# A change to a kernel

A Trainium2 kernel in raw Bass. Each change is traced through the code before it is run; then its result is given, and at the end why.

## The inputs

From the reference program:

~~~python
kernel_name = 'mk_seq_postln_d2_jaxref_r8_99f123'
~~~

The reference program's inputs, by name, type and shape:

~~~text
L0_attn_x: float32 [8, 256, 128]
L0_attn_W_dkv: float32 [128, 32]
L0_attn_W_uk: float32 [32, 512]
L0_attn_W_uv: float32 [32, 512]
L0_attn_W_dq: float32 [128, 64]
L0_attn_W_uq: float32 [64, 512]
L0_attn_W_qr: float32 [64, 256]
L0_attn_W_kr: float32 [128, 32]
L0_attn_W_out: float32 [512, 128]
L0_attn_idx_wq: float32 [128, 256]
L0_attn_idx_wk: float32 [128, 64]
L0_attn_idx_w: float32 [4]
L0_attn_raw_delta: float32 [16]
L0_ffn_Wr: float32 [128, 8]
L0_ffn_br: float32 [8]
L0_ffn_W1: float32 [8, 128, 512]
L0_ffn_W2: float32 [8, 512, 128]
L1_attn_A: float32 [128, 16, 16]
L1_attn_Bp: float32 [128, 16]
L1_attn_Cp: float32 [128, 16]
L1_attn_Dp: float32 [128]
L1_attn_Wg: float32 [128, 128]
L1_attn_bg: float32 [128]
L1_attn_gamma: float32 [128]
L1_attn_beta: float32 [128]
L1_ffn_enc_W: float32 [128, 256]
L1_ffn_enc_b: float32 [256]
L1_ffn_s2c_W: float32 [256, 64]
L1_ffn_s2c_b: float32 [64]
L1_ffn_rW1: float32 [64, 64]
L1_ffn_rb1: float32 [64]
L1_ffn_rW2: float32 [64, 8]
L1_ffn_rb2: float32 [8]
L1_ffn_We1: float32 [8, 64, 128]
L1_ffn_be1: float32 [8, 128]
L1_ffn_We2: float32 [8, 128, 64]
L1_ffn_be2: float32 [8, 64]
L1_ffn_c2s_W: float32 [64, 256]
L1_ffn_c2s_b: float32 [256]
L1_ffn_dec_W: float32 [256, 128]
L1_ffn_dec_b: float32 [128]
L1_ffn_ln_g: float32 [128]
L1_ffn_ln_b: float32 [128]
~~~

## The kernel

This version passes the check below. Parts that the changes do not touch are left out, as marked.

~~~python
from contextlib import ExitStack
import numpy as np
import concourse.bass as bass
from concourse import mybir
F32 = mybir.dt.float32
BF16 = mybir.dt.bfloat16
U32 = mybir.dt.uint32
I32 = mybir.dt.int32
ALU = mybir.AluOpType
ACT = mybir.ActivationFunctionType
AX = mybir.AxisListType.X
B, L, D = 8, 256, 128
# ... lines 13 to 21 left out
    def up(self):
        self.n += 1
        return self.sem
def constants():
    cols, at = [], {}
    def put(name, a):
        a = np.asarray(a, np.float32).reshape(128, -1)
        start = sum(c.shape[1] for c in cols)
        cols.append(a)
        at[name] = (start, start + a.shape[1])
    p = np.arange(128)
# ... lines 33 to 39 stand in the diff
    t = np.arange(L)
    ang = [(t.astype(np.float32)[:, None] * theta[None]).astype(np.float32),
           ((t + np.maximum(t - 63, 0)).astype(np.float32)[:, None] * theta[None]).astype(np.float32)]
    tab = np.stack([np.stack([np.cos(a.astype(np.float64)), np.sin(a.astype(np.float64))], 1) for a in ang], 1)
    put("rope", tab.reshape(2, 128, 4, 16).transpose(1, 0, 2, 3))
# ... lines 45 to 47 left out
    put("h1", np.concatenate([c, c, z, s, s, z]))
    put("h2", np.concatenate([-s, -s, z, c, c, z]))
    put("h3", np.concatenate([z, z + 1, z, z]))
    s192 = np.arange(192)
    put("im1", np.where(s192[None] <= p[:, None] + 64, 0.0, -BIG))
    put("im0", np.where(np.arange(64)[None] <= p[:, None] % 64, 0.0, -BIG))
    put("t128", np.broadcast_to(128 * np.arange(16), (128, 16)))
    put("iotat", np.broadcast_to(np.arange(NT + 7), (128, NT + 7)))
    put("eps", np.full((128, 1), 1e-5))
    put("mpi", np.full((128, 1), -np.pi))
    j, h, tt = p // 32, (p // 4) % 8, p % 4
    for r in range(4):
        for t0 in ([192 + 16 * r] + ([64 + 16 * r] if r < 2 else [])):
            tok = t0 + 4 * j + tt
            s0 = (t0 // 64 - 1) * 64
# ... lines 63 to 65 left out
            near = (col[None] // 32 == tt[:, None]) & (col[None] % 32 < tok[:, None] - 63)
            m = np.concatenate([ok, near], 1)
            if t0 < 96:
# ... lines 69 to 80 left out
STEPS = [(b, r) for b in range(B) for r in range(16)]
NSTEP = len(STEPS)
FAR = {}
for _k, (_b, _r) in enumerate(STEPS):
    if _r >= 4:
        FAR[_k] = len(FAR)
# ... lines 87 to 95 left out
    both = []
    for n in range(max(len(side), len(main))):
        both += side[n:n + 1] + main[n:n + 1]
    before = both + [("keep", 0), ("parts", 0), ("parts", 1)]
    after = [("vw", 0), ("vw", 1), ("rotv", 1, 0), ("rotv", 1, 1)] + top_pieces(1) + [("keep", 1)]
# ... lines 101 to 103 left out
def later_pieces():
    out = [("ki",), ("qi",)] + top_pieces(2) + top_pieces(0) + [("keep", 0), ("cq",), ("kv",)]
    out += [("q", i) for i in range(4)] + [("abs",), ("exp",), ("soft",), ("parts", 0), ("parts", 1), ("kt",)] + 3 * [("rest",)]
    out += [("kl",), ("rotg", 0), ("rotv", 1, 0), ("rotv", 1, 1), ("turn", 0, 0), ("turn", 0, 1)] + top_pieces(1)
    out += [("keep", 1), ("rotg", 2), ("turn", 1, 0), ("turn", 1, 1), ("rotv", 3, 0), ("rotv", 3, 1)]
    return out + [("turn", 2, 0), ("turn", 2, 1), ("turn", 3, 0), ("turn", 3, 1)]
def pieces_by_step():
    out = {k: [] for k in range(-1, NSTEP + LAST + 8)}
    before, after = first_pieces()
# ... lines 113 to 116 left out
        at = max(32 * (p - 1) + 10, len(after) // 2 + 1)
# ... lines 118 to 120 left out
        at = 32 * p + 40
# ... lines 122 to 126 left out
PIECES = pieces_by_step()
TURNS = max(k for k in PIECES if PIECES[k]) + 1
def raised(counts, n):
    out = {}
    for k in PIECES:
        for p, x in PIECES[k]:
            for i in range(counts(x)):
                n += 1
                out[p, x, i] = n
# ... lines 136 to 142 stand in the diff
    return 4 + (PE_AT[p, x, i] - 1) % 2
# ... lines 144 to 155 stand in the diff
    return (128 if far else 96), far, future
SLOTS = {"OH": 3, "Gs": 4, "Vg": 5, "P": 4, "PT": 3}
def attention_memory(nc, ctx, m, idxd):
    def sb(name, shape, dt=F32):
        return ctx.enter_context(nc.sbuf_tensor(name, shape, dt))
    m.idxd = idxd
    m.WP = WP = sb("WP", [128, PACK_COLS])
    def w(name, rows=slice(0, 128)):
        return WP[rows, PACK_AT[name][0]:PACK_AT[name][1]]
# ... lines 165 to 171 left out
    m.QT = sb("QT", [128, 2, NH * 512])
# ... lines 173 to 177 left out
    m.qa, m.qb = sb("qa", [128, NH, 2, 16]), sb("qbuf", [128, NH, 2, 16])
    m.ka, m.kb = sb("ka", [128, 2, 2, 16]), sb("kb", [128, 2, 2, 16])
    m.Kt, m.Kf = sb("Kt", [128, 4, 128]), sb("Kf", [128, 2, 128])
    m.RL, m.I1, m.V8 = sb("RL", [128, 4, 192]), sb("I1", [128, 3, 192]), sb("V8", [128, 3, 32])
# ... lines 182 to 187 stand in the diff
    m.Gs, m.Vg = sb("Gs", [128, SLOTS["Gs"], 512]), sb("Vg", [128, SLOTS["Vg"], 4, 32])
    m.P, m.mx = sb("P", [128, SLOTS["P"], 288]), sb("mx", [128, SLOTS["P"], 4])
    m.PT, m.SM = sb("PT", [128, SLOTS["PT"], 384]), sb("SUMS", [128, 3, 4])
    m.OS, m.pcT = sb("OSUM", [128, 2, 4, 32]), sb("pcT", [128, 2, 2, 128])
    m.turned = sb("turned", [8, 512])
def sp_attention(sp, s, m, a, f0, x, const):
# ... lines 194 to 206 left out
    sp.wait_ge(s["zero"], 1)
    for k in range(0, TILES * 128, 512):
        w = min(512, TILES * 128 - k)
        sp.dma_start(zv[:, k:k + w], m.zero[:, 0:w]).then_inc(s["g_z"], 16)
    sp.dma_start(m.X0[:, :, :], x.rearrange("b (h p) d -> p (b h) d", p=128)).then_inc(s["g_xtok"], 16)
    for b in range(B):
        p, o = b // 2, b % 2
        sp.wait_ge(s["prep_dve"], DVE_AT[p, ("top", o, 3), 0])
# ... lines 215 to 217 left out
        if b >= 2:
            sp.wait_ge(s["oh"], FAR[STEP_OF[b - 2, 15]] + 1)
        sp.dma_start(m.BC[:, o, :], m.idxd[b, :].partition_broadcast(128)).then_inc(s[f"g_b{o}"], 16)
def pe_attention(pe, s, m, bank):
    ident = m.ident
    freed = {}
    def take(at):
        if at in freed:
            pe.wait_ge(*freed[at])
    def piece(p, x):
        xs = slice(512 * p, 512 * p + 512)
        what = x[0]
# ... lines 230 to 237 left out
        if what == "ki":
            pe.wait_ge(s["g_wi"], 16)
            pe.wait_ge(s[f"g_x{p}"], 16)
            pe.matmul(fill()[:, :], m.Wi[:, 0:128], m.XT[:, xs], start=True, stop=True).then_inc(s["prep_pe"], 1)
            freed[prep_bank(p, x)] = by_act(p, x)
        elif what == "qi":
            for g in range(2):
                pe.matmul(fill(g)[:, :], m.Wi[:, 128 + 128 * g:256 + 128 * g], m.XT[:, xs], start=True, stop=True).then_inc(s["prep_pe"], 1)
                freed[prep_bank(p, x, g)] = by_act(p, x) if g else by_dve(p, x)
        elif what == "mm":
# ... lines 248 to 250 left out
            if k == 2:
                pe.wait_ge(*by_dve(p, ("qi",)))
                pe.wait_ge(*by_act(p, ("qi",)))
            for f in range(2):
                bk, r = fill(f), slice(64 * f, 64 * f + 64)
                for g in range(2):
                    for o, b in rows_of:
                        tq = 256 * b + half
                        t = pe.matmul(bk[o:o + half, g * width:g * width + width], m.qiT[r, g, tq:tq + half],
                                      m.kiT[r, 256 * b:256 * b + width], start=True, stop=True)
                t.then_inc(s["prep_pe"], 1)
                freed[prep_bank(p, x, f)] = by_act(p, x, f)
        elif what == "cq":
            pe.wait_ge(s["g_w"], 16)
            pe.wait_ge(s[f"g_x{p}"], 16)
            pe.matmul(fill()[0:64, :], m.Wp[:, 0:64], m.XT[:, xs], start=True, stop=True).then_inc(s["prep_pe"], 1)
            freed[prep_bank(p, x)] = by_dve(p, x)
        elif what == "kv":
# ... lines 269 to 275 left out
            t.then_inc(s["prep_pe"], 1)
            freed[prep_bank(p, x)] = by_act(p, x, 1)
        elif what == "q":
# ... lines 279 to 281 left out
            pe.matmul(fill()[:, :], m.cqT[:, 128 * i:128 * i + 128], m.Wq2, start=True, stop=True).then_inc(s["prep_pe"], 1)
            freed[prep_bank(p, x)] = by_dve(p, x)
        elif what == "kl":
            pe.wait_ge(s["kt"], p + 1)
# ... lines 286 to 288 left out
            t.then_inc(s["prep_pe"], 1)
# ... lines 290 to 293 left out
            t.then_inc(s["prep_pe"], 1)
            freed[prep_bank(p, x, 1)] = by_act(p, x, 1)
        elif what == "turn":
            i, f = x[1:]
            if f == 0:
                pe.wait_ge(*by_dve(p, ("rotv", i, 1) if (p, ("rotv", i, 1), 0) in DVE_AT else ("q", i)))
                pe.wait_ge(s["rotg"], 4 * p + i + 1)
# ... lines 301 to 303 left out
            t.then_inc(s["prep_pe"], 1)
            freed[prep_bank(p, x)] = by_act(p, x)
        elif what == "vw":
# ... lines 307 to 312 left out
            t.then_inc(s["prep_pe"], 1)
            freed[prep_bank(p, x)] = by_dve(p, x)
        elif what == "out":
# ... lines 316 to 321 left out
            t.then_inc(s["prep_pe"], 1)
            freed[prep_bank(p, x)] = s["y"], p + 1
        elif what == "xt":
# ... lines 325 to 327 left out
            for i in range(4):
                t = pe.transpose(bk[:, 128 * i:128 * i + 128], m.X0[:, 4 * p + i, :], ident)
            t.then_inc(s["prep_pe"], 1)
            freed[prep_bank(p, x)] = s["xt"], p + 1
        elif what == "route":
# ... lines 333 to 335 left out
            pe.matmul(fill()[0:8, :], m.Wr[:, :], m.XT[:, xs], start=True, stop=True).then_inc(s["prep_pe"], 1)
            freed[prep_bank(p, x)] = by_dve(p, x)
        elif what == "logit":
            pe.wait_ge(*by_dve(p, ("route",)))
            bk = fill()
            for i in range(4):
                t = pe.transpose(bk[:, 8 * i:8 * i + 8], m.turned[:, 128 * i:128 * i + 128], ident[0:8, 0:8])
            t.then_inc(s["prep_pe"], 1)
            freed[prep_bank(p, x)] = s["logit"], p + 1
    def gather(k):
        b, r = STEPS[k]
        t0, o, q = 16 * r, b % 2, (b // 2) % 2
        if k not in FAR:
            return
# ... lines 350 to 362 stand in the diff
            t = pe.matmul(bk[:, :], part, one, start=(n == 0), stop=(n == len(terms) - 1))
        t.then_inc(s["gath"], 1)
        freed[at] = s["gs"], f + 1
    def score(k):
        b, r = STEPS[k]
        t0, o, q, p = 16 * r, b % 2, (b // 2) % 2, b // 2
        tq = 256 * o + t0
        near, far, future = spans(r)
        s0 = 256 * o + max(t0 // 64 - 1, 0) * 64
        if r % 8 == 0:
            if r == 0 and o == 0:
                pe.wait_ge(s["prep_act"], ACT_AT[p, ("kl",), 1])
            pe.wait_ge(s["prep_act"], ACT_AT[p, ("turn", 2 * o + r // 8, 1), 0])
        at = RING["score", k]
        bk = bank[at]
# ... lines 378 to 393 stand in the diff
            return
        at = RING["turn", k]
        bk = bank[at]
        take(at)
        if x in FAR:
            f = FAR[x]
# ... lines 400 to 406 stand in the diff
            Py = m.P[:, y % SLOTS["P"], :]
            pe.wait_ge(s["exp"], y + 1)
            t = pe.transpose(bk[0:near, 0:128], Py[:, 0:near], ident)
            if far:
# ... lines 411 to 419 stand in the diff
        near, far, future = spans(r)
        i = r // 4
        v = m.CK[0:near, q, 2 * o, :] if i < 2 else m.CM[:, q, o, :] if i == 2 else m.CK[:, q, 2 * o + 1, :]
        c0 = 32 * (r % 4)
        bk, PTk = bank[6 + chunk % 2], m.PT[:, k % SLOTS["PT"], :]
# ... lines 425 to 439 stand in the diff
    def heads(k):
        if k % 4 != 3:
            return
        chunk = k // 4
        pe.wait_ge(s["os"], chunk + 1)
        at = RING["heads", k]
        take(at)
        turned = ident.rearrange("p (j h x t) -> p x h j t", j=4, h=2, x=4)
        for n in range(4):
            for y in range(4):
                t = pe.matmul(bank[at][32 * y:32 * y + 32, 32 * n:32 * n + 32], m.OS[:, chunk % 2, n, :],
                              turned[:, y, :, :, :], start=True, stop=True)
        t.then_inc(s["hd"], 1)
        freed[at] = s["pct"], chunk + 1
    pe.wait_ge(s["g_w"], 16)
    for f in range(2):
        r = slice(64 * f, 64 * f + 64)
        for k in range(4):
            t = pe.matmul(bank[4 + f][0:64, 32 * k:32 * k + 32], m.WuqT[r, k, :], m.WukT[r, k, :], start=True, stop=True)
        t.then_inc(s["prep_pe"], 1)
        freed[4 + f] = s["prep_dve"], f + 1
# ... lines 461 to 475 stand in the diff
    def piece(p, x):
        q = p % 2
        what = x[0]
        def filled(i=0):
            act.wait_ge(s["prep_pe"], PE_AT[p, x, i])
            return bank[prep_bank(p, x, i)]
        if what == "ki":
            act.activation(m.kiT[:, :], filled()[:, :], ACT.Copy).then_inc(s["prep_act"], 1)
        elif what == "qi":
            act.activation(m.qiT[:, 1, :], filled(1)[:, :], ACT.Copy).then_inc(s["prep_act"], 1)
        elif what == "mm":
# ... lines 487 to 489 left out
            for f in range(2):
                bk = filled(f)
                if f == 0 and other[0] >= 0:
                    act.wait_ge(s["prep_dve"], DVE_AT[other[0], ("sum", other[1], 1), 0])
                act.activation(m.RL[:, f:4:2, 0:width], bk[:, 0:2 * width].rearrange("p (h s) -> p h s", h=2),
                               ACT.Relu).then_inc(s["prep_act"], 1)
        elif what == "kv":
            bk = filled()
            kv = bk[:, 0:256].rearrange("p (i f) -> p i f", i=4)
            if p >= 2:
                act.wait_ge(s["val"], 32 * (p - 1))
            act.activation(m.CM[:, q, :, :], bk[:, 256:320].rearrange("p (o f) -> p o f", o=2), ACT.Copy)
            act.activation(m.CK[:, q, :, :], kv[:, :, 0:32], ACT.Copy).then_inc(s["prep_act"], 1)
            if p:
                act.wait_ge(s["prep_dve"], DVE_AT[p - 1, ("rotv", 3, 1), 0])
                act.wait_ge(s["rotg"], 4 * p)
            act.activation(m.M[:, :, 0:32], kv[:, :, 32:64], ACT.Copy).then_inc(s["prep_act"], 1)
        elif what == "q":
            i = x[1]
            act.activation(m.M[:, i, 32:288], filled()[:, 256:512], ACT.Copy).then_inc(s["prep_act"], 1)
        elif what == "abs":
            act.wait_ge(s["prep_act"], ACT_AT[p, ("q", 3), 0])
            if p:
                act.wait_ge(s["prep_dve"], DVE_AT[p - 1, ("soft",), 0])
            act.activation(m.AB[:, :, :], m.M[:, :, :], ACT.Abs).then_inc(s["prep_act"], 1)
        elif what == "exp":
            act.wait_ge(s["prep_act"], ACT_AT[p, ("abs",), 0])
            act.activation(m.AB[:, :, :], m.AB[:, :, :], ACT.Exp, scale=-1.0).then_inc(s["prep_act"], 1)
# ... lines 518 to 523 stand in the diff
        elif what == "turn":
            i, f = x[1:]
            dst = m.QT[:, q, :].rearrange("p (g h t) -> p h g t", h=NH, t=4)[:, 4 * f:4 * f + 4, 32 * i:32 * i + 32, :]
            act.activation(dst, filled()[:, :].rearrange("p (h g t) -> p h g t", h=4, t=4), ACT.Copy).then_inc(s["prep_act"], 1)
        elif what == "norm":
# ... lines 529 to 531 left out
        elif what == "xt":
            act.activation(m.XT[:, 512 * p:512 * p + 512], filled()[:, :], ACT.Copy).then_inc(s["xt"], 1)
    def heads(k):
        if k % 4 != 3:
            return
        chunk, r = k // 4, STEPS[k][1]
        f, g = r // 8, (r // 4) % 2
        act.wait_ge(s["hd"], chunk + 1)
        act.activation(m.pcT[:, f, :, 64 * g:64 * g + 64].rearrange("p h (s t) -> p h s t", t=16),
                       bank[RING["heads", k]][:, 0:128].rearrange("p (s h t) -> p h s t", s=4, h=2), ACT.Copy).then_inc(s["pct"], 1)
    def turn(k):
        x, y = k - 3, k - 5
        if ("turn", k) not in RING:
            return
        bk = bank[RING["turn", k]]
        if 0 <= y < NSTEP:
# ... lines 548 to 560 stand in the diff
        width = near + (128 if far else 0) + (32 if future else 0)
        Pk = m.P[:, k % SLOTS["P"], 0:width]
        act.wait_ge(s["mx"], k + 1)
        act.activation(Pk, Pk if far else bank[RING["score", k]][:, 0:width], ACT.Exp, scale=SCALE, bias=m.mx[:, k % SLOTS["P"], 1:2],
                       accum_out=m.SM[:, (k // 4) % 3, k % 4:k % 4 + 1]).then_inc(s["exp"], 1)
    act.wait_ge(s["g_w"], 16)
    act.activation(m.RD, m.RD, ACT.Exp, scale=-1.0).then_inc(s["rd"], 1)
    act.wait_ge(s["angle"], 1)
    act.wait_ge(s["g_c0"], 16)
    act.activation(m.sd[:, :], m.RD, ACT.Sin, scale=float(np.float32(2 * np.pi)), bias=m.c("mpi")).then_inc(s["rd"], 1)
    act.activation(m.cd[:, :], m.RD, ACT.Sin, scale=float(np.float32(np.pi))).then_inc(s["rd"], 1)
# ... lines 572 to 579 stand in the diff
        for p, x in PIECES[k]:
            piece(p, x)
def dve_attention(v, s, m, bank, dv):
    c = m.c
    def piece(p, x):
        q = p % 2
        what = x[0]
        def filled():
            v.wait_ge(s["prep_pe"], PE_AT[p, x, 0])
            return bank[prep_bank(p, x)]
        M, KG = m.M, m.KG
        if what == "qi":
            v.tensor_copy(m.qiT[:, 0, :], filled()[:, :]).then_inc(s["prep_dve"], 1)
        elif what == "sum":
# ... lines 594 to 596 left out
            if half == 0:
# ... lines 598 to 600 left out
                v.wait_ge(s["prep_act"], ACT_AT[p, ("mm", k), 1])
            for h in (0, 1) if half == 0 else (2, 3):
# ... lines 603 to 606 left out
                t.then_inc(s["prep_dve"] if h == 3 else dv.up(), 1)
        elif what == "top":
# ... lines 609 to 611 left out
            if r == 0:
                v.wait_ge(s["prep_dve"], DVE_AT[p, ("sum", k, 1), 0])
# ... lines 614 to 620 left out
            else:
# ... lines 622 to 625 left out
                v.tensor_copy(m.IXb[:, k, :], m.IX[:, k, :]).then_inc(s["prep_dve"], 1)
        elif what == "cq":
            v.tensor_copy(m.cqT[:, :], filled()[0:64, :]).then_inc(s["prep_dve"], 1)
        elif what == "q":
            i = x[1]
            v.wait_ge(s["prep_act"], ACT_AT[p, x, 0])
            v.tensor_copy(m.Qtok[:, i, :, 32:64], filled()[:, 0:256].rearrange("p (h f) -> p h f", h=NH)).then_inc(s["prep_dve"], 1)
        elif what == "soft":
            v.wait_ge(s["prep_act"], ACT_AT[p, ("soft",), 0])
            v.scalar_tensor_tensor(out=M[:, :, :], in0=M[:, :, :], scalar=0.0, in1=m.AB[:, :, :], op0=ALU.max, op1=ALU.add).then_inc(s["prep_dve"], 1)
        elif what == "parts":
# ... lines 637 to 642 left out
            if x[1] == 0:
                v.wait_ge(s["prep_dve"], DVE_AT[p, ("soft",), 0])
                v.tensor_copy(m.SRC[:, :, 0:32], M[:, :, 0:32]).then_inc(dv.up(), 1)
                v.wait_ge(s["src"], p + 1)
                v.wait_ge(dv.sem, dv.n)
                if p >= 2:
                    v.wait_ge(s["gath"], FAR[STEP_OF[2 * p - 3, 15]] + 1)
# ... lines 650 to 652 left out
            else:
# ... lines 654 to 661 left out
                v.tensor_copy(m.KS[64:128, q, :, :], KG[0:64, q, :, 1, :]).then_inc(s["prep_dve"], 1)
        elif what == "rotv":
# ... lines 664 to 666 left out
            if half == 0:
                cs, sn = [m.RT[:, i % 2, 0, f, :].unsqueeze(1).unsqueeze(1).to_broadcast([128, NH, 2, 16]) for f in range(2)]
                v.wait_ge(s["prep_dve"], DVE_AT[p, ("soft",), 0])
# ... lines 670 to 673 left out
            else:
# ... lines 675 to 678 left out
                v.tensor_tensor(Q[:, i, :, 80:96], xb[:, :, 1, :], xa[:, :, 0, :], ALU.subtract).then_inc(s["prep_dve"], 1)
        elif what == "vw":
# ... lines 681 to 686 left out
            t.then_inc(s["prep_dve"], 1)
# ... lines 688 to 698 left out
        elif what == "route":
            v.tensor_scalar(m.turned[:, :], filled()[0:8, :], m.br[:, :], None, ALU.add).then_inc(s["prep_dve"], 1)
        elif what == "logit":
            v.tensor_copy(m.logit[:, 4 * p:4 * p + 4, :], filled()[:, 0:32].rearrange("p (i e) -> p i e", e=8)).then_inc(s["logit"], 1)
    def one_hot(k):
        b, r = STEPS[k]
        if k not in FAR:
# ... lines 706 to 719 stand in the diff
            return
        f = FAR[k]
        v.wait_ge(s["gath"], f + 1)
        v.tensor_tensor(m.Gs[:, f % SLOTS["Gs"], :].rearrange("p (t k) -> p t k", k=32), bank[RING["gather", k]][:, :].rearrange("p (t k) -> p t k", k=32),
                        m.GT[:, :].unsqueeze(1).to_broadcast([128, 16, 32]), ALU.mult).then_inc(s["gs"], 1)
    def score(k):
        r = STEPS[k][1]
        near, far, future = spans(r)
        width = near + (128 if far else 0) + (32 if future else 0)
        bk, mx = bank[RING["score", k]], m.mx[:, k % SLOTS["P"], :]
        if far and k == 4:
            v.wait_ge(s["g_c1"], 16)
        v.wait_ge(s["score"], k + 1)
        if far:
            v.tensor_tensor_reduce(out=m.P[:, k % SLOTS["P"], 0:width], in0=bk[:, 0:width], in1=c(f"mask{16 * r if future else r % 4}"),
                                   scale=1.0, scalar=LOW, op0=ALU.add, op1=ALU.max, accum_out=mx[:, 0:1]).then_inc(dv.up(), 1)
        else:
            v.tensor_reduce(mx[:, 0:1], bk[:, 0:width], AX, ALU.max).then_inc(dv.up(), 1)
        v.wait_ge(dv.sem, dv.n)
        v.tensor_scalar(mx[:, 1:2], mx[:, 0:1], -SCALE, None, ALU.mult).then_inc(s["mx"], 1)
    def divide(k):
# ... lines 741 to 744 left out
        v.wait_ge(s["exp"], k + 1)
        v.reciprocal(sums, sums).then_inc(dv.up(), 1)
        v.wait_ge(dv.sem, dv.n)
        v.wait_ge(s["val"], k + 1)
# ... lines 749 to 776 left out
    for f in range(2):
        v.wait_ge(s["prep_pe"], f + 1)
        v.tensor_copy(m.Wq2[:, 0:256].rearrange("p (k f c) -> p f k c", f=2, c=32)[:, f, :, :],
                      bank[4 + f][0:64, 0:128].rearrange("p (k c) -> p k c", c=32)).then_inc(s["prep_dve"], 1)
    for p, x in PIECES[-1]:
        piece(p, x)
    for k in range(TURNS):
        if k < NSTEP:
# ... lines 785 to 794 stand in the diff
    gp = Tally(s["pool"])
    def rotate(p, i):
        mq = m.M[:, i, 32:288].rearrange("p (h f j) -> p h f j", h=NH, f=2)
        xa, xb, Q = m.pa, m.pb, m.Qtok
        if p and i == 0:
            g.wait_ge(s["prep_pe"], PE_AT[p - 1, ("turn", 3, 1), 0])
        g.wait_ge(s["prep_dve"], DVE_AT[p, ("soft",), 0])
        for k in (1,) if (p == 0 or i % 2) else (0, 1):
            at = 96 if k else 0
            cs, sn = [m.RT[:, i % 2, k, f, :].unsqueeze(1).unsqueeze(1).to_broadcast([128, NH, 2, 16]) for f in range(2)]
            g.tensor_tensor(xa[:, :, :, :], mq, cs, ALU.mult).then_inc(gp.up(), 1)
            g.tensor_tensor(xb[:, :, :, :], mq, sn, ALU.mult).then_inc(gp.up(), 1)
            g.wait_ge(gp.sem, gp.n)
            g.tensor_tensor(Q[:, i, :, at:at + 16], xa[:, :, 0, :], xb[:, :, 1, :], ALU.subtract).then_inc(gp.up(), 1)
            t = g.tensor_tensor(Q[:, i, :, at + 16:at + 32], xb[:, :, 0, :], xa[:, :, 1, :], ALU.add)
            if k == 0:
                t.then_inc(gp.up(), 1)
                g.tensor_tensor(Q[:, i, :, 64:80], xb[:, :, 0, :], xa[:, :, 1, :], ALU.add).then_inc(gp.up(), 1)
                g.tensor_tensor(Q[:, i, :, 80:96], xb[:, :, 1, :], xa[:, :, 0, :], ALU.subtract).then_inc(gp.up(), 1)
                g.wait_ge(gp.sem, gp.n)
        t.then_inc(s["rotg"], 1)
        g.wait_ge(s["rotg"], 4 * p + i + 1)
    def piece(p, x):
        q = p % 2
        what = x[0]
        if what == "kv":
            ck = m.CK[:, q, :, :]
            g.wait_ge(s["prep_act"], ACT_AT[p, ("kv",), 0])
            if p:
                g.wait_ge(s["prep_dve"], DVE_AT[p - 1, ("parts", 1), 0])
                g.wait_ge(s["prep_pe"], PE_AT[p - 1, ("kl",), 1])
            g.tensor_copy(m.SRC[:, :, 32:64], ck).then_inc(s["src"], 1)
            g.tensor_copy(m.Kt[:, :, 32:64], ck).then_inc(gp.up(), 1)
            g.tensor_copy(m.Kf[:, :, 32:64], ck[:, 0:4:2, :]).then_inc(gp.up(), 1)
        elif what == "kt":
            g.wait_ge(s["prep_dve"], DVE_AT[p, ("soft",), 0])
            if p == 0:
                g.wait_ge(s["rt"], 1)
            for o in range(2):
                mk = m.M[:, 2 * o:2 * o + 2, 0:32].rearrange("p i (f j) -> p i f j", f=2)
                cs, sn = [m.RT[:, :, 0, f, :].unsqueeze(2).to_broadcast([128, 2, 2, 16]) for f in range(2)]
                g.tensor_tensor(m.ka[:, :, :, :], mk, cs, ALU.mult).then_inc(gp.up(), 1)
                g.tensor_tensor(m.kb[:, :, :, :], mk, sn, ALU.mult).then_inc(gp.up(), 1)
                g.wait_ge(gp.sem, gp.n)
                g.tensor_tensor(m.Kt[:, 2 * o:2 * o + 2, 96:112], m.ka[:, :, 0, :], m.kb[:, :, 1, :], ALU.subtract).then_inc(gp.up(), 1)
                g.tensor_tensor(m.Kt[:, 2 * o:2 * o + 2, 112:128], m.kb[:, :, 0, :], m.ka[:, :, 1, :], ALU.add).then_inc(gp.up(), 1)
                g.wait_ge(gp.sem, gp.n)
            g.tensor_copy(m.Kf[:, :, 0:32], m.Kt[:, 0:4:2, 96:128]).then_inc(s["kt"], 1)
        elif what == "rotg":
            rotate(p, x[1])
        elif what == "rotv" and x[2]:
            rotate(p, x[1])
# ... lines 847 to 852 stand in the diff
    for k in range(TURNS):
        for p, x in PIECES[k]:
            piece(p, x)
def dve_stats(v, s, m, dv, p, k=0):
    for i in range(4 * p, 4 * p + 4):
# ... lines 858 to 901 left out
    def sb(name, shape, dt=F32):
        return ctx.enter_context(nc.sbuf_tensor(name, shape, dt))
# ... lines 904 to 906 left out
    m.oneb, m.before = sb("oneb", [128, 128], BF16), sb("before", [128, 128], BF16)
    m.route, m.rest, m.ones8 = sb("route", [128, NT, E]), sb("rest", [128, E]), sb("ones8", [128, E])
    m.top, m.pick = sb("top", [128, NT]), sb("pick", [128, NT])
    m.hot, m.hotb, m.rank = sb("hot", [128, NT, E]), sb("hotb", [128, NT, E], BF16), sb("rank", [128, NT, E])
# ... lines 911 to 917 left out
    def sb(name, shape, dt=F32):
        return ctx.enter_context(nc.sbuf_tensor(name, shape, dt))
# ... lines 920 to 927 left out
def level(m, x):
    what, p = x[:2]
    PA, PB = m.PA, m.PB
# ... lines 931 to 936 left out
    far = [PA[0], PA[1], PA[2], PA[3]]
# ... lines 938 to 944 left out
    before = [y for y in SW[:SW.index(x)] if y[0] in "AabWcd" and y[:-1] != x[:-1]]
    return before[-1] if before else None
def pe_weights(pe, s, m, bank, x, freed):
    what = x[0]
# ... lines 949 to 951 left out
    bk = bank[5 + n % 3]
# ... lines 953 to 977 left out
    else:
        dst, lhs, rhs, w, cols = level(m, x)
        if what in "ab" and x[2] == 0 and what == "a":
            pe.wait_ge(s["w_pool"], W_POOL["V"] + x[1] + 1)
# ... lines 982 to 985 left out
    t.then_inc(s["w_mm"], 1)
    if what in "UH":
# ... lines 988 to 990 left out
def copied_out(e, copy, s, m, bank, x, done):
# ... lines 992 to 998 left out
    e.wait_ge(s["w_mm"], n + 1)
# ... lines 1000 to 1010 left out
def dve_weights(v, s, m, bank, x):
    what = x[0]
# ... lines 1013 to 1015 left out
    elif x == ("W", 0):
        v.wait_ge(s["w_pool"], W_POOL["W"])
        dve_spread(v, m, m.BX, m.Vr).then_inc(s["w_dve"], 1)
    if what in "AabWcd" and x[-1] % 2 == 0:
        copied_out(v, lambda dst, src: v.tensor_copy(dst, src), s, m, bank, x, s["w_v"])
    elif what == "U":
        n = SW_GROUP[x]
        v.wait_ge(s["w_mm"], n + 1)
        v.tensor_copy(m.Uc[:, :, 0:1], bank[5 + n % 3][:, 0:16].unsqueeze(2)).then_inc(s["w_dve"], 1)
    elif what == "H":
# ... lines 1026 to 1029 left out
        v.wait_ge(s["w_mm"], n + 1)
# ... lines 1031 to 1036 left out
def pool_weights(g, s, m, x):
    what = x[0]
    if what == "U":
        g.wait_ge(s["g_na"], 16)
        g.tensor_copy(m.Vc[:, :, 0:1].rearrange("p g o -> p (g o)"), m.Bc).then_inc(s["w_pool"], 1)
    elif what == "a" and x[2] == 0:
# ... lines 1043 to 1045 left out
        if p == 0:
            g.wait_ge(s["w_dve"], W_DVE["U"])
            g.wait_ge(s["w_pool"], W_POOL["V"])
# ... lines 1049 to 1054 left out
        g.tensor_copy(lhs[:, :, 128:128 + w], m.Vc[:, :, 0:w]).then_inc(s["w_pool"], 1)
    elif x == ("W", 0):
# ... lines 1057 to 1061 left out
        t.then_inc(s["w_pool"], 1)
        g.memset(m.Hk[:, 0:15, :], 0.0).then_inc(s["w_pool"], 1)
    elif what == "H":
        g.wait_ge(s["w_pool"], W_POOL["H"])
# ... lines 1066 to 1087 left out
def pe_experts(pe, s, m, bank):
    hots = m.hotb[:, :, :].rearrange("p i e -> p (i e)")
    before, between, after = pieces_at()
    freed, at = {}, {}
# ... lines 1092 to 1094 left out
    def turn(k):
# ... lines 1096 to 1099 left out
        pe.transpose(bank[0][:, 0:128], m.Xs[:, k, :], m.ident).then_inc(s["e_xm"], 1)
        freed[0] = s["e_xt"], k + 1
    def first(k):
        at[k] = pe.value_load(m.tei[0:1, k:k + 1], min_val=0, max_val=(E0 - 1) * NF)
# ... lines 1104 to 1106 left out
        pe.matmul(bank[n][:, :], m.XsT[:, k % NB, :], m.W1[:, bass.ds(at[k], NF)], start=True, stop=True).then_inc(s["e_hm"], 1)
        freed[n] = s["e_h"], k + 1
    def second(k):
# ... lines 1110 to 1113 left out
        t.then_inc(s["e_htm"], 1)
        freed[3] = s["e_ht"], k + 1
    def third(k):
# ... lines 1117 to 1122 left out
        t.then_inc(s["e_ym"], 1)
        freed[4] = s["e_ys"], k + 1
    pe.wait_ge(s["e_one"], 2)
# ... lines 1126 to 1129 left out
    t.then_inc(s["e_rank"], 1)
    for k in range(NT):
        t = pe.matmul(bank[1][:, 0:E0], m.oneb[:, :], hots[:, E0 * k:E0 * k + E0], start=(k == 0), stop=(k == NT - 1))
    t.then_inc(s["e_rank"], 1)
# ... lines 1134 to 1152 left out
    before, between, after = pieces_at()
# ... lines 1154 to 1182 left out
    before, between, after = pieces_at()
# ... lines 1184 to 1246 left out
    before, between, after = pieces_at()
# ... lines 1248 to 1268 left out
    def sb(name, shape, dt=F32):
        return ctx.enter_context(nc.sbuf_tensor(name, shape, dt))
# ... lines 1271 to 1274 left out
def scan_bank(what, k=0):
# ... lines 1276 to 1299 left out
    freed[n] = s["n_wg"], 1
# ... lines 1301 to 1304 left out
        freed[n] = s["xt"], 4 + p + 1
# ... lines 1306 to 1314 left out
        freed[n] = s["n_xp"], p + 1
# ... lines 1316 to 1321 left out
        freed[n] = s["n_sig"], p + 1
# ... lines 1323 to 1330 left out
        freed[n] = (s["n_ua"] if k % 2 else s["n_uv"]), k // 2 + 1
# ... lines 1332 to 1368 left out
        freed[n] = (s["n_ya"] if k % 2 else s["n_yv"]), k // 2 + 1
# ... lines 1370 to 1431 left out
    g.tensor_tensor(m.XP[:, :, :], m.XP[:, :, :], m.bet1[:, :].unsqueeze(1).to_broadcast([128, NT, 128]), ALU.add).then_inc(s["n_xb"], 1)
# ... lines 1433 to 1477 left out
def pool_twice(g, s, m, j, gam, XP):
    for p in range(3):
# ... lines 1480 to 1483 left out
        g.tensor_tensor(yp, yp, gam[:, :].unsqueeze(1).to_broadcast([128, 4, 128]), ALU.mult).then_inc(s["ln_gg"], 1)
        g.wait_ge(s["ln_gg"], n + 1)
        g.tensor_tensor(yp, yp, XP[:, 4 * p:4 * p + 4, :], ALU.add).then_inc(s["ln_gg"], 1)
# ... lines 1487 to 1501 left out
    def sb(name, shape, dt=F32):
        return ctx.enter_context(nc.sbuf_tensor(name, shape, dt))
# ... lines 1504 to 1533 left out
    def sb(name, shape, dt=F32):
        return ctx.enter_context(nc.sbuf_tensor(name, shape, dt))
# ... lines 1536 to 1557 left out
def pe_mixture(pe, s, m, bank, freed):
    def take(what, p, i=0):
# ... lines 1560 to 1564 left out
        n, bk = take("xt", p)
        turned_tiles(pe, s, m, bk, p, 12 + p)
        freed[n] = s["xt"], 8 + p + 1
# ... lines 1568 to 1575 left out
        n, bk = take("sc", p)
# ... lines 1577 to 1580 left out
        freed[n] = s["m_ct"], p + 1
    def router(p):
        n, bk = take("r1", p)
        pe.wait_ge(s["m_ct"], p + 1)
        pe.matmul(bk[0:64, :], m.Wr1[:, :], m.CT[0:64, 512 * p:512 * p + 512], start=True, stop=True).then_inc(s["m_r1m"], 1)
        freed[n] = s["m_t1"], p + 1
    def logits(p):
        n, bk = take("r2", p)
        pe.wait_ge(s["m_t1"], p + 1)
        pe.matmul(bk[0:8, :], m.Wr2[:, :], m.T1[:, p % 2, :], start=True, stop=True).then_inc(s["m_r2m"], 1)
        freed[n] = s["m_lt"], p + 1
    def logits_turned(p):
        n, bk = take("lt", p)
# ... lines 1594 to 1597 left out
        freed[n] = s["m_lg"], p + 1
# ... lines 1599 to 1618 left out
        n, bk = take("de", p)
# ... lines 1620 to 1625 left out
        freed[n] = s["m_yb"], p + 1
# ... lines 1627 to 1630 left out
    pe.wait_ge(s["m_we1"], 1)
    for t in range(7):
# ... lines 1633 to 1635 left out
        if t == 0:
            n, bk = take("gt", 0)
            pe.wait_ge(s["m_hg"], 1)
            pe.transpose(bk[:, 0:128], m.hg[:, :, :, :].rearrange("p f k i -> p (f k i)"), m.ident).then_inc(s["m_gtm"], 1)
# ... lines 1640 to 1644 left out
def act_mixture(act, s, m, bank):
# ... lines 1646 to 1680 left out
    for t in range(7):
# ... lines 1682 to 1684 left out
        if t == 0:
            act.wait_ge(s["m_gtm"], 1)
            act.activation(m.gtT[:, :], bank[MIX_BANK["gt", 0, 0]][:, 0:128], ACT.Copy).then_inc(s["m_gtt"], 1)
# ... lines 1688 to 1718 left out
        for k, hot in enumerate((h1, h2)):
# ... lines 1720 to 1729 left out
        for k, hot in enumerate((h1, h2)):
# ... lines 1731 to 1771 left out
def pool_mixture(g, s, m):
    g.wait_ge(s["g_m"], 16 * MIX_LOADS)
    g.wait_ge(s["ln_gg"], 6)
    g.memset(m.We1[64:128, :, :], 0.0).then_inc(s["m_we1"], 1)
    g.wait_ge(s["m_we1"], 1)
    g.wait_ge(s["m_lg"], 4)
    g.tensor_tensor(m.XB[:, :, :], m.X0[:, :, :], m.bet2[:, :].unsqueeze(1).to_broadcast([128, NT, 128]), ALU.add).then_inc(s["n_xb"], 1)
    g.wait_ge(s["n_xb"], 2)
# ... lines 1780 to 1792 stand in the diff
            return ctx.enter_context(nc.sbuf_tensor(name, shape, dt))
        s = {n: ctx.enter_context(nc.semaphore(f"s_{n}")) for n in DMA_SEMS + PE_SEMS + ACT_SEMS + DVE_SEMS + POOL_SEMS}
        bank = [ctx.enter_context(nc.psum_tensor(f"bank{i}", [128, 512], F32)) for i in range(8)]
        m = Space()
        m.C = C = sb("C", [128, CONST.shape[1]])
        m.c = lambda name: C[:, CAT[name][0]:CAT[name][1]]
        m.ident = m.c("ident")
# ... lines 1800 to 1802 left out
        m.Wr, m.br, m.zero, m.logit = sb("Wr", [128, 8]), sb("br", [8, 1]), sb("zero", [128, 512]), sb("logit", [128, NT, 8])
# ... lines 1804 to 1852 left out
def kernel(**inputs):
# ... lines 1854 to 1875 left out
    heads = {"Wp": np.concatenate([a0["W_dq"], a0["W_dkv"], a0["W_kr"]], 1),
# ... lines 1877 to 1895 left out
~~~

## The check

Each version is built for the chip and then run in the instruction-level simulator with its race detector on. The run must end, and the outputs must be finite and agree with the reference within bounds. A version can fail by a data race, a semaphore race, a deadlock, NaN or inf, wrong values, a read of memory that it has not written, or a refusal by the build. The simulator fills memory that was never written with NaN and refuses most reads of bytes that still belong to an earlier tile.

## Change 1, to the kernel above

~~~diff
--- before.py
+++ after.py
@@ -33,7 +33,7 @@
     put("ident", np.eye(128))
     put("d8", p[:, None] % 8 == np.arange(8)[None])
     put("rep", p[:, None] % 8 == p[None] % 8)
-    put("iotap", np.stack([p, p % 64, 128 + p % 64], 1))
+    put("iotap", np.stack([p, p % 64, 128 + p % 64, p % 32, 128 + p % 32], 1))
     put("iota8", np.broadcast_to(np.arange(8), (128, 8)))
     half = 16
     theta = (1.0 / np.float32(10000.0) ** (np.float32(2.0) * np.arange(half, dtype=np.float32) / np.float32(32))).astype(np.float32)
@@ -136,7 +136,8 @@
     return out
 PE_AT = raised(lambda x: {"ki": 1, "qi": 2, "mm": 2, "cq": 1, "kv": 1, "q": 1, "kl": 2, "turn": 1, "vw": 1, "route": 1, "logit": 1,
                           "xt": 1, "out": 1}.get(x[0], 0), 2)
-ACT_AT = raised(lambda x: {"ki": 1, "qi": 1, "mm": 2, "kv": 2, "q": 1, "abs": 1, "exp": 1, "soft": 1, "kl": 2, "turn": 1}.get(x[0], 0), 0)
+ACT_AT = raised(lambda x: {"ki": 1, "qi": 1, "mm": 2, "kv": 2, "q": 1, "abs": 1, "exp": 1, "soft": 1, "kl": 2, "turn": 1,
+                           "parts": x[-1]}.get(x[0], 0), 0)
 DVE_AT = raised(lambda x: {"qi": 1, "sum": x[-1], "top": int(x[-1] == 3), "cq": 1, "q": 1, "soft": 1, "parts": x[-1], "rotv": x[-1],
                            "vw": 1, "route": 1}.get(x[0], 0), 2)
 def prep_bank(p, x, i=0):
@@ -144,12 +145,13 @@
 def ring_banks():
     out = {}
     for k in range(TURNS):
-        for what, x, runs in (("heads", k - 8, k % 4 == 3), ("turn", k, k - 3 in FAR or 0 <= k - 5 < NSTEP), ("score", k - 3, True),
-                              ("gather", k - 1, k - 1 in FAR)):
+        for what, x, runs in (("turn", k, k - 3 in FAR or 0 <= k - 5 < NSTEP), ("score", k - 3, True), ("gather", k - 1, k - 1 in FAR),
+                              ("heads", k - 8, k % 4 == 3)):
             if runs and 0 <= x < NSTEP + 5:
                 out[what, x] = len(out) % 4
     return out
 RING = ring_banks()
+TURNED = {k: sum(1 for what, x in RING if what == "turn" and x <= k) for k in range(TURNS)}
 def spans(r):
     t0 = 16 * r
     far, future = t0 >= 64, 64 <= t0 < 96
@@ -182,6 +184,7 @@
     m.IX, m.IXb = sb("IX", [128, 3, 32], U32), sb("IXb", [128, 3, 32], BF16)
     m.KL, m.KF = sb("KL", [128, 2, 512]), sb("KF", [128, 2, 2, 32])
     m.KG, m.KS = sb("KG", [128, 2, 4, 3, 128], BF16), sb("KS", [128, 2, 4, 128], BF16)
+    m.KZ, m.KT = sb("KZ", [128, 2, 4, 128], BF16), sb("KT", [128, 2, 4, 128], BF16)
     m.CK, m.CM = sb("CK", [128, 2, 4, 32]), sb("CM", [128, 2, 2, 32])
     m.BC = sb("BC", [128, 2, 6144], BF16)
     m.OH, m.OH2 = sb("OH", [128, SLOTS["OH"], 512], BF16), sb("OH2", [128, SLOTS["OH"], 512], BF16)
@@ -350,13 +353,18 @@
         f, at = FAR[k], RING["gather", k]
         bk = bank[at]
         hot, hot2 = m.OH[:, f % SLOTS["OH"], :], m.OH2[:, f % SLOTS["OH"], :]
-        terms = [(m.KG[:, q, 2 * o, n, :], hot) for n in range(3)]
-        if t0 < 128:
-            terms = [(m.KS[:, q, 2 * o, :], hot), (m.KG[0:64, q, 2 * o, 2, :], hot[0:64])]
-        if t0 >= 192:
-            terms += [(m.KS[:, q, 2 * o + 1, :], hot2), (m.KG[0:64, q, 2 * o + 1, 2, :], hot2[0:64])]
+        if t0 < 96:
+            terms = [(m.KT[:, q, 2 * o, :], hot)]
+        elif t0 < 128:
+            terms = [(m.KS[:, q, 2 * o, :], hot), (m.KZ[:, q, 2 * o, :], hot)]
+        else:
+            terms = [(m.KG[:, q, 2 * o, n, :], hot) for n in range(3)]
+        if 192 <= t0 < 224:
+            terms += [(m.KT[:, q, 2 * o + 1, :], hot2)]
+        elif t0 >= 224:
+            terms += [(m.KS[:, q, 2 * o + 1, :], hot2), (m.KZ[:, q, 2 * o + 1, :], hot2)]
         if r == 4 and o == 0:
-            pe.wait_ge(s["prep_dve"], DVE_AT[b // 2, ("parts", 1), 0])
+            pe.wait_ge(s["prep_act"], ACT_AT[b // 2, ("parts", 1), 0])
         pe.wait_ge(s["oh"], f + 1)
         take(at)
         for n, (part, one) in enumerate(terms):
@@ -378,16 +386,22 @@
         take(at)
         rows = m.QT[:, q, 8 * tq:8 * tq + 128]
         t = pe.matmul(bk[:, 0:near], rows, m.KL[:, q, s0:s0 + near], start=True, stop=True)
-        if far:
-            f = FAR[k]
-            pe.wait_ge(s["gs"], f + 1)
-            for j in range(4):
-                t = pe.matmul(bk[32 * j:32 * j + 32, 128:256], m.QT[:, q, 8 * tq + 32 * j:8 * tq + 32 * j + 32],
-                              m.Gs[:, f % SLOTS["Gs"], 128 * j:128 * j + 128], start=True, stop=True)
-            if future:
-                t = pe.matmul(bk[:, 256:288], rows, m.KF[:, q, o, :], start=True, stop=True)
+        if future:
+            pe.matmul(bk[:, 256:288], rows, m.KF[:, q, o, :], start=True, stop=True)
+        if not far:
+            t.then_inc(s["score"], 1)
+        freed[at] = (s["mx"] if far else s["exp"]), k + 1
+    def far_score(k):
+        if k not in FAR:
+            return
+        b, r = STEPS[k]
+        q, tq = (b // 2) % 2, 256 * (b % 2) + 16 * r
+        f, bk = FAR[k], bank[RING["score", k]]
+        pe.wait_ge(s["gs"], f + 1)
+        for j in range(4):
+            t = pe.matmul(bk[32 * j:32 * j + 32, 128:256], m.QT[:, q, 8 * tq + 32 * j:8 * tq + 32 * j + 32],
+                          m.Gs[:, f % SLOTS["Gs"], 128 * j:128 * j + 128], start=True, stop=True)
         t.then_inc(s["score"], 1)
-        freed[at] = (s["mx"] if far else s["exp"]), k + 1
     def turn(k):
         x, y = k - 3, k - 5
         if ("turn", k) not in RING:
@@ -400,7 +414,6 @@
             pe.wait_ge(s["gs"], f + 1)
             for j in range(4):
                 t = pe.transpose(bk[:, 384 + 32 * j:416 + 32 * j], m.Gs[32:64, f % SLOTS["Gs"], 128 * j:128 * j + 128], ident[32:64, 32:64])
-            t.then_inc(s["vgm"], 1)
             freed[at] = s["vg"], f + 1
         if 0 <= y < NSTEP:
             near, far, future = spans(STEPS[y][1])
@@ -411,9 +424,9 @@
                 t = pe.transpose(bk[:, 128:256], Py[:, 128:256], ident)
             if future:
                 t = pe.transpose(bk[0:32, 256:384], Py[:, 256:288], ident)
-            t.then_inc(s["ptm"], 1)
             if x not in FAR:
                 freed[at] = s["pt"], y + 1
+        t.then_inc(s["turned"], 1)
     def value(k):
         b, r = STEPS[k]
         o, q, chunk = b % 2, (b // 2) % 2, k // 4
@@ -425,15 +438,19 @@
         if r % 4 == 0:
             take(6 + chunk % 2)
         pe.wait_ge(s["pt"], k + 1)
-        t = pe.matmul(bk[:, c0:c0 + 32], PTk[0:near, 0:128], v, start=True, stop=not far)
         if far:
             f = FAR[k]
             pe.wait_ge(s["vg"], f + 1)
+        for j in range(4):
+            t = pe.matmul(bk[32 * j:32 * j + 32, c0:c0 + 32], PTk[0:near, 32 * j:32 * j + 32], v, start=True, stop=not far)
+        if far:
             for j in range(4):
                 t = pe.matmul(bk[32 * j:32 * j + 32, c0:c0 + 32], PTk[:, 128 + 32 * j:160 + 32 * j],
                               m.Vg[:, f % SLOTS["Vg"], j, :], start=False, stop=not future)
         if future:
-            t = pe.matmul(bk[:, c0:c0 + 32], PTk[0:32, 256:384], m.CM[0:32, q, o, :], start=False, stop=True)
+            for j in range(4):
+                t = pe.matmul(bk[32 * j:32 * j + 32, c0:c0 + 32], PTk[0:32, 256 + 32 * j:288 + 32 * j], m.CM[0:32, q, o, :],
+                              start=False, stop=True)
         t.then_inc(s["val"], 1)
         if r % 4 == 3:
             freed[6 + chunk % 2] = s["os"], chunk + 1
@@ -461,15 +478,17 @@
     for p, x in PIECES[-1]:
         piece(p, x)
     for k in range(TURNS):
-        if 0 <= k - 8 < NSTEP:
-            heads(k - 8)
-        if 0 <= k - 6 < NSTEP:
-            value(k - 6)
         turn(k)
         if 0 <= k - 3 < NSTEP:
             score(k - 3)
         if 0 <= k - 1 < NSTEP:
             gather(k - 1)
+        if 0 <= k - 3 < NSTEP:
+            far_score(k - 3)
+        if 0 <= k - 6 < NSTEP:
+            value(k - 6)
+        if 0 <= k - 8 < NSTEP:
+            heads(k - 8)
         for p, x in PIECES[k]:
             piece(p, x)
 def act_attention(act, s, m, bank):
@@ -518,6 +537,13 @@
         elif what == "soft":
             act.wait_ge(s["prep_act"], ACT_AT[p, ("exp",), 0])
             act.activation(m.AB[:, :, :], m.AB[:, :, :], ACT.Ln, bias=1.0).then_inc(s["prep_act"], 1)
+        elif what == "parts" and x[1]:
+            act.wait_ge(s["prep_dve"], DVE_AT[p, x, 0])
+            if p == 0:
+                act.wait_ge(s["blank"], 1)
+            for n in range(3):
+                act.activation(m.KT[32 * n:32 * n + 32, q, :, :], m.KG[0:32, q, :, n, :], ACT.Copy)
+            act.activation(m.KZ[0:64, q, :, :], m.KG[0:64, q, :, 2, :], ACT.Copy).then_inc(s["prep_act"], 1)
         elif what == "kl":
             act.activation(m.KL[:, q, :], filled()[:, :], ACT.Copy).then_inc(s["prep_act"], 1)
             act.activation(m.KF[:, q, :, :], filled(1)[:, 0:256].rearrange("p (o s) -> p o s", o=2)[:, :, 64:96], ACT.Copy).then_inc(s["prep_act"], 1)
@@ -548,13 +574,13 @@
             near, far, future = spans(STEPS[y][1])
             PTy = m.PT[:, y % SLOTS["PT"], :]
             rows, cols = (128, 256) if far else (near, 128)
-            act.wait_ge(s["ptm"], y + 1)
+            act.wait_ge(s["turned"], TURNED[k])
             if future:
                 act.activation(PTy[0:32, 256:384], bk[0:32, 256:384], ACT.Copy)
             act.activation(PTy[0:rows, 0:cols], bk[0:rows, 0:cols], ACT.Copy).then_inc(s["pt"], 1)
         if x in FAR:
             f = FAR[x]
-            act.wait_ge(s["vgm"], f + 1)
+            act.wait_ge(s["turned"], TURNED[k])
             act.activation(m.Vg[:, f % SLOTS["Vg"], :, :], bk[:, 384:512].rearrange("p (j f) -> p j f", j=4), ACT.Copy).then_inc(s["vg"], 1)
     def score(k):
         near, far, future = spans(STEPS[k][1])
@@ -572,8 +598,8 @@
     for p, x in PIECES[-1]:
         piece(p, x)
     for k in range(TURNS):
-        if 0 <= k - 8 < NSTEP:
-            heads(k - 8)
+        if 0 <= k - 9 < NSTEP:
+            heads(k - 9)
         turn(k)
         if 0 <= k - 3 < NSTEP:
             score(k - 3)
@@ -706,14 +732,15 @@
             return
         f, t0, slot = FAR[k], 16 * r, FAR[k] % SLOTS["OH"]
         at = m.BC[:, b % 2, (t0 - 64) * 32:(t0 - 64) * 32 + 512]
-        few = c("iotap")[:, 1:2] if t0 < 128 else c("iotap")[:, 0:1]
+        few = 3 if t0 < 96 else 1 if t0 < 128 else 0
         if r == 4:
             v.wait_ge(s[f"g_b{b % 2}"], 16 * (b // 2 + 1))
         if f >= SLOTS["OH"]:
             v.wait_ge(s["gath"], f - SLOTS["OH"] + 1)
-        t = v.tensor_scalar(m.OH[:, slot, :], at, few, None, ALU.is_equal)
+        t = v.tensor_scalar(m.OH[:, slot, :], at, c("iotap")[:, few:few + 1], None, ALU.is_equal)
         if t0 >= 192:
-            t = v.tensor_scalar(m.OH2[:, slot, :], at, c("iotap")[:, 2:3], None, ALU.is_equal)
+            few = 4 if t0 < 224 else 2
+            t = v.tensor_scalar(m.OH2[:, slot, :], at, c("iotap")[:, few:few + 1], None, ALU.is_equal)
         t.then_inc(s["oh"], 1)
     def gathered(k):
         if k not in FAR:
@@ -785,10 +812,10 @@
             one_hot(k)
         if 0 <= k - 7 < NSTEP:
             divide(k - 7)
+        if 0 <= k - 1 < NSTEP:
+            gathered(k - 1)
         if 0 <= k - 3 < NSTEP:
             score(k - 3)
-        if 0 <= k - 1 < NSTEP:
-            gathered(k - 1)
         for p, x in PIECES[k]:
             piece(p, x)
 def pool_attention(g, s, m):
@@ -847,6 +874,8 @@
     g.memset(m.zero[:, :], 0.0).then_inc(s["zero"], 1)
     g.memset(m.Kt[:, :, :], 0.0).then_inc(gp.up(), 1)
     g.memset(m.Kf[:, :, :], 0.0).then_inc(gp.up(), 1)
+    g.memset(m.KT[:, :, :, :], 0.0)
+    g.memset(m.KZ[:, :, :, :], 0.0).then_inc(s["blank"], 1)
     g.wait_ge(gp.sem, gp.n)
     for p, x in PIECES[-1]:
         piece(p, x)
@@ -1780,13 +1809,13 @@
     pool_twice(g, s, m, 16, m.gam2, m.XB)
 DMA_SEMS = """g_x0 g_x1 g_x2 g_x3 g_c0 g_c1 g_w g_wi g_wo g_r g_z g_xtok g_i0 g_i1 g_b0 g_b1 g_na g_nt g_f1 g_f2 g_fs
 g_ld0 g_ld1 g_ld2 g_ld3 g_ld4 g_st0 g_st1 g_st2 g_st3 g_g0 g_g1 g_g2 g_g3 g_nw g_m g_mg g_mb0 g_mb1 g_mb2 g_mb3 g_out""".split()
-PE_SEMS = """prep_pe gath score vgm ptm val hd po xtm e_rank e_xm e_hm e_htm e_ym w_mm
+PE_SEMS = """prep_pe gath score turned val hd po xtm e_rank e_xm e_hm e_htm e_ym w_mm
 n_wgm n_xpm n_gm n_um n_sm n_ym m_enm m_scm m_r1m m_r2m m_ltm m_hem m_exm m_csm m_dem m_gtm""".split()
 ACT_SEMS = """prep_act rd pct pt vg exp xt ln_rt ln_na e_route e_h e_ys w_a n_sig n_ua n_ea n_ya
 m_en m_t1 m_gx m_hea m_sm m_y m_gtt""".split()
 DVE_SEMS = """prep_dve dve angle rt logit oh gs mx os y st ln_st ln_sh ln_nv
 e_place e_xt e_ht w_v w_dve n_wg n_xp n_ga n_uv n_ev n_yv m_ct m_lt m_lg m_ge m_hg m_hev m_pr m_ot m_yb""".split()
-POOL_SEMS = """pool zero src kt rotg e_one w_pool n_set n_xb ln_gg m_we1""".split()
+POOL_SEMS = """pool blank zero src kt rotg e_one w_pool n_set n_xb ln_gg m_we1""".split()
 def program(nc, x, a, f0, a1, f1, const, out):
     with ExitStack() as ctx:
         def sb(name, shape, dt=F32):
~~~

### Trace

**1. Hunks in order.**
- `iotap`: gains two columns, `p % 32` and `128 + p % 32`.
- `ACT_AT`: counts one increment for `("parts", 1)`.
- `ring_banks`: per-turn order becomes turn, score, gather, heads. New `TURNED`.
- New bf16 `KZ`, `KT` of [128,2,4,128], together 4 KiB per partition.
- PE `gather`: terms come from KT/KS/KZ/KG, and it waits on `prep_act`.
- PE `score`: split into `score` and `far_score`.
- PE `turn`: one semaphore, `turned`.
- PE `value`: near and future products split by 32-row groups.
- PE loop reordered. ACT `parts` copies added. ACT waits on `turned`. ACT heads moves from k-8 to k-9.
- DVE `few` columns; `gathered` moves before `score`. Pool memsets KT and KZ, raising `blank`. Semaphore lists edited.

**2. Gather arithmetic.** A far token reaches s < tok-63.
- t0=64,80: s ≤ 31. `few = 3` gives OH[p]=(idx == p%32). KT rows 0-31, 32-63 and 64-95 hold KG parts 0, 1, 2, so one matmul sums the three. Slots of rank ≥ tok-63 may carry an index ≥ 32 and now give zero instead of a row; the mask `col % 32 < tok - 63` removes exactly those slots, and zero is finite.
- t0=96,112: s ≤ 63. KS carries two parts; KZ rows 0-63 carry the third.
- t0=128..176: s ≤ 127, the three KG terms as before.
- t0=192,208: s ≤ 159, so the second tile needs rows 0-31, and column 4 compares with 128+p%32. KT fits.
- t0=224,240: s ≤ 191; column 2 with KS and KZ.

The values are whole numbers below 256, exact in bf16.

**3. Are rows 96-127 of KT and 64-127 of KZ ever unwritten?** Hot rows there can be 1, so NaN would matter. Pool issues `g.memset(m.KT...)` and then the KZ memset with `.then_inc(s["blank"], 1)`. KT carries no increment of its own. Each Q7 core takes the next instruction only after its share of the last, and an instruction completes when all eight have landed their writes, so `blank` covers both. ACT waits on it at p=0, before its own copies, and PE waits on `ACT_AT[b // 2, ("parts", 1), 0]`. Both regions are written first, for q=0 and q=1 alike.

**4. ACT copies.** They start at partitions 0, 32, 64 with 32 rows, and 0 with 64; SBUF to SBUF in bf16. The three KT copies carry no increment, but ScalarE is strict FIFO and the KZ copy increments last. The source is ordered by `act.wait_ge(s["prep_dve"], DVE_AT[p, x, 0])`.

Reuse at p=2: ACT overwrites KT[q=0], which batches 0 and 1 read. DVE parts 0 waits for `FAR[STEP_OF[2 * p - 3, 15]] + 1`, batch 1's last gather; parts 1 follows it, and ACT follows that. In the other direction, DVE rewrites KG[0] at p=2 only after those gathers, which had waited for ACT's read. Both directions are ordered.

Counting: the branch `what == "parts" and x[1]` runs once per p and raises once, matching `"parts": x[-1]`. Later `kl` and `turn` targets move with it.

**5. Ring and PE order.** PE issues turn, score, gather, heads, the same order as the ring. `far_score(k-3)` writes a score bank after gather(k-1) took the next one, a different bank. `freed` was set in `score` to mx k+1, which DVE raises only after `score` k+1, itself raised by `far_score`. So nobody reuses the bank early.

Distances: a bank comes back four allocations later and a turn holds at most four. In steady turn K with T,S,G, T(K) waits for gather(K-3) via gs, S(K) for T(K-1) via pt/vg, and G(K) for score(K-4) via mx or exp. On a heads turn H(K) waits for gather(K-2). Afterwards T(K+2) or later waits for `pct`, which ACT raises in turn K+1. Every one belongs to an earlier turn of the consumer.

**6. Could the waits form a cycle?** PE turn K needs gs(K-3) from DVE turn K-2, exp(K-5) from ACT turn K-2, pt(K-6) from ACT turn K-1, oh(K-1) from DVE turn K-1 and os(K-8) from DVE turn K-1. DVE turn K needs gath(K-1) and score(K-3) from PE turn K, issued in that order, which matches the moved `gathered`. ACT turn K needs mx from DVE turn K, turned from PE turn K and hd from PE turn K-1. No backward edge appears.

ACT heads for step 32p+31 now runs in turn 32p+40. The printed `at = 32 * p + 40` looks like the place of the output piece, whose lines are left out; PE would then wait in a turn where ACT issues heads first. That placement cannot be confirmed.

**7. `turned`.** PE raises once per ring turn; `TURNED[5]` is 1, `TURNED[6]` is 2, `TURNED[7]` is 3. `t` is set whichever branch ran. ACT copies pt, then vg, so freeing on vg covers both. All transposes of the bank now end before ACT reads, so there is no overlap in that bank.

**8. Slots with the moved calls.**
- PT (3): y is read by value at PE turn y+6; y+3 is written after turned(y+8).
- Vg (5): read at turn x+6, rewritten after turn x+8 at the earliest.
- Gs (4): read by turn and far_score in turn x+3; f+4 needs a gather in turn x+5 or later.
- P and mx (4): P is read by PE turn(k+5), which waits exp k+1; rewrites need score k+5 from PE turn k+7.
- OH (3): `gath` ≥ f-2 covers slot f-3.

All are ordered by completion increments.

**9. `value` accumulation.** Does the split break the bits? `start=True` with 32 output rows clears bank × one quadrant. Near j=0..3 each clear their own quadrant, then far j adds with start=False, then future j. Earlier columns in the bank are finished sums, and clearing bits keeps data. Output start 32j is a legal column tile; the future operand uses rows 0-31, the same first row group as the 128-row products, so no different row tile writes the bank concurrently.

**10. `score` for non-far steps.** `t.then_inc(s["score"], 1)` fires in `score` and `far_score` returns at once. Counts stay in step order: step 3 raises to 4, step 4 (far) to 5. Future implies far, so the unassigned future matmul precedes `far_score`'s increment.

**11. Remainder.** The total of SBUF cannot be formed from the print; growth is 4 KiB plus 8 bytes. `blank` and `turned` are in the semaphore lists; the printed uses of `vgm` and `ptm` are gone.

**12. Weighing.** No fault was found. The riskiest new access is PE reading KT/KZ with full 128-row hot vectors, closed by `act.wait_ge(s["blank"], 1)` and PE's `prep_act` wait. The remaining doubt is the unseen output-piece placement against ACT's later heads, and space. The forecast is a pass.

Verdict before the run: it passes the check (chance of passing: 86 in 100).

### Result

The version passed the check. It also gave the right result on a Trainium2 chip.

## Why change 1 passed

A near version failed with a data race:

~~~text
RaceCondition: Serialization hazard (Pool instruction with Q7 core 6 writing SBUF partitions 96-111 then Pool instruction with Q7 core 0 writing SBUF partitions 96-111): the earlier instruction is Pool instruction #7 and engine Pool is only synchronized with Pool instructions through #4 when the current instruction issues; two Q7 cores both reading, or both writing, the same 16 SBUF partitions at the same time can corrupt data and hang the Pool engine (seen on trn2 hardware). Make the Pool engine wait for the earlier instruction's completion before it issues the current one.
Earlier instruction:
[cut]
~~~

From that version to this one:

~~~diff
--- before.py
+++ after.py
@@ -410,4 +410,10 @@
         bk = bank[at]
         take(at)
+        if x in FAR:
+            f = FAR[x]
+            pe.wait_ge(s["gs"], f + 1)
+            for j in range(4):
+                t = pe.transpose(bk[:, 384 + 32 * j:416 + 32 * j], m.Gs[32:64, f % SLOTS["Gs"], 128 * j:128 * j + 128], ident[32:64, 32:64])
+            freed[at] = s["vg"], f + 1
         if 0 <= y < NSTEP:
             near, far, future = spans(STEPS[y][1])
@@ -420,13 +426,6 @@
                 t = pe.transpose(bk[0:32, 256:384], Py[:, 256:288], ident)
             if x not in FAR:
-                t.then_inc(s["turned"], 1)
                 freed[at] = s["pt"], y + 1
-        if x in FAR:
-            f = FAR[x]
-            pe.wait_ge(s["gs"], f + 1)
-            for j in range(4):
-                t = pe.transpose(bk[:, 384 + 32 * j:416 + 32 * j], m.Gs[:, f % SLOTS["Gs"], 128 * j:128 * j + 128], ident[:, 32:64])
-            t.then_inc(s["turned"], 1)
-            freed[at] = s["vg"], f + 1
+        t.then_inc(s["turned"], 1)
     def value(k):
         b, r = STEPS[k]
@@ -541,8 +540,8 @@
         elif what == "parts" and x[1]:
             act.wait_ge(s["prep_dve"], DVE_AT[p, x, 0])
+            if p == 0:
+                act.wait_ge(s["blank"], 1)
             for n in range(3):
                 act.activation(m.KT[32 * n:32 * n + 32, q, :, :], m.KG[0:32, q, :, n, :], ACT.Copy)
-            if p == 0:
-                act.wait_ge(s["blank"], 1)
             act.activation(m.KZ[0:64, q, :, :], m.KG[0:64, q, :, 2, :], ACT.Copy).then_inc(s["prep_act"], 1)
         elif what == "kl":
@@ -876,8 +875,7 @@
     g.memset(m.Kt[:, :, :], 0.0).then_inc(gp.up(), 1)
     g.memset(m.Kf[:, :, :], 0.0).then_inc(gp.up(), 1)
-    g.memset(m.KT[96:128, :, :, :], 0.0).then_inc(gp.up(), 1)
+    g.memset(m.KT[:, :, :, :], 0.0)
+    g.memset(m.KZ[:, :, :, :], 0.0).then_inc(s["blank"], 1)
     g.wait_ge(gp.sem, gp.n)
-    g.memset(m.KZ[64:128, :, :, :], 0.0).then_inc(s["blank"], 1)
-    g.wait_ge(s["blank"], 1)
     for p, x in PIECES[-1]:
         piece(p, x)
~~~

The easiest place to break is the Pool prologue, where the new blanks follow full-height memsets with no wait between them. In this version the printed memsets `m.zero[:, :]`, `m.Kt[:, :, :]`, `m.Kf[:, :, :]`, `m.KT[:, :, :, :]` and `m.KZ[:, :, :, :]` all start at partition 0. Each Q7 core therefore writes the same 16 partitions every time, and its own program order suffices.

The near version had `g.memset(m.KT[96:128, :, :, :], 0.0)`. Cores are counted from the operand's start partition, so core 0 wrote partitions 96-111 while core 6 could still be writing them for an earlier full-height memset. Pool was synchronized only through #4 and the earlier instruction was #7. The later of the pair is the memset of `KT`: no other printed Pool memset puts core 0 on partitions 96-111. The earlier is a full-height one, likely that of `m.Kf`. The rule is the message's, and its core 6 and core 0 fit cores counted from each operand's start partition.

The full `KT` memset also covers rows 0 to 95, which ACT writes. `act.wait_ge(s["blank"], 1)` now stands ahead of the three `KT` copies and orders them directly. Behind them, the pair would rest on longer chains, such as the one through Pool's `src` copy, which follows the memsets, and DVE's `parts` pieces (not run). `blank` is raised by the `KZ` memset, and every core reaches it after its share of `KT`.

The trace in hindsight. Step 3 decided it: `blank` covers both memsets and ACT waits on it before its copies. It stopped short of the risk the near run shows: it never compared the start partitions of neighbouring Pool memsets. Recounted and right: 4 KiB plus 8 bytes, `TURNED` 1, 2, 3 at turns 5, 6, 7, the ring distances, and score counts 4 and 5. Step 6 left open the output piece against ACT's later heads, whose placement lines are left out, and step 11 the space total; the pass settles both for this version.

To carry over. When a memset or other Pool instruction is added or cut to part of the partitions, compare its start partition with that of the unwaited Pool instructions before it.
